# A change to a kernel

A Trainium2 kernel in raw Bass. Each change is traced through the code before it is run; then its result is given, and at the end why.

## The inputs

From the reference program:

~~~python
kernel_name = 'mk_prb_d1_jaxref_r4_9ba0bd'
~~~

The reference program's inputs, by name, type and shape:

~~~text
L0_attn_hidden_states: float32 [1, 2048, 512]
L0_attn_Wq: float32 [512, 384]
L0_attn_Wk: float32 [512, 384]
L0_attn_Wv: float32 [512, 768]
L0_attn_Wa: float32 [512, 6]
L0_attn_Wb: float32 [512, 6]
L0_attn_Wg: float32 [512, 768]
L0_attn_Wo: float32 [768, 512]
L0_attn_conv_wq: float32 [384, 4]
L0_attn_conv_wk: float32 [384, 4]
L0_attn_conv_wv: float32 [768, 4]
L0_attn_A_log: float32 [6]
L0_attn_dt_bias: float32 [6]
L0_attn_norm_weight: float32 [128]
L0_ffn_gate_cp: float32 [8134]
L0_ffn_up_cp: float32 [8134]
L0_ffn_down_cp: float32 [8134]
~~~

## The kernel

This version passes the check below. Parts that the changes do not touch are left out, as marked.

~~~python
import concourse.bass as bass
from concourse import mybir
from contextlib import ExitStack
import numpy as np
F32 = mybir.dt.float32
F16 = mybir.dt.float16
BF16 = mybir.dt.bfloat16
U8 = mybir.dt.uint8
ALU = mybir.AluOpType
ACT = mybir.ActivationFunctionType
T_ALL, D = 2048, 512
HB = D // 128
# ... lines 13 to 15 left out
NCH = ST // CH
NH, DK, DV = 6, 64, 128
NPAIR = NH // 2
KD, VD = NH * DK, NH * DV
TAPS = 4
NQK = 2 * KD // 128
NV = VD // 128
NBLK = NQK + NV
# ... lines 24 to 39 left out
    t = np.linspace(0.0, NCP - 1.0, n, dtype=np.float64)
    i = np.clip(np.floor(t).astype(np.int64), 0, NCP - 2)
    first = i.reshape(NCOL, 128)[:, 0]
    knot = (i.reshape(NCOL, 128) == first[:, None]).sum(axis=1)
    frac = (t.reshape(NCOL, 128)[:, 0] - first).astype(np.float32).reshape(128, NCR)
    step = (NCP - 1.0) / (n - 1)
    powers = np.stack([(np.arange(128) * step) ** k for k in range(4)])
    hi = powers.astype(np.float16)
    lo = (powers - hi).astype(np.float16)
    shift = np.arange(NCOL) - first
    cuts = [0] + [int(c) for c in np.nonzero(np.diff(shift))[0] + 1] + [NCOL]
    runs = [(a, b, int(first[a])) for a, b in zip(cuts[:-1], cuts[1:])]
    rows = np.arange(128, dtype=np.float32).reshape(128, 1)
    return runs, frac, knot.astype(np.float32), rows, np.concatenate([hi, lo, hi]).astype(np.float32)
class At:
    def __init__(self, reg, off):
        self.reg, self.off = reg, off
    def val(self, per, n):
        assert self.first() or self.off * per + n > 0
        return self.off * per + n if self.reg is None else self.reg * per + (self.off * per + n)
    def idx(self):
        return self.off if self.reg is None else self.reg + self.off
    def first(self):
        return self.reg is None and self.off == 0
class Steps:
    def __init__(self, per):
        self.per, self.n = per, 0
    def start(self, at):
        assert self.n in (0, self.per), (self.n, self.per)
        self.at, self.n = at, 0
    def next(self):
        self.n += 1
        return self.at.val(self.per, self.n)
def bank_uses():
# ... lines 74 to 82 stand in the diff
        order += [(2, ("D", c, 0)), (3, ("D", c, 1))] + [(4 + p, ("KQ", c, p)) for p in range(len(KQ_HEADS))]
    order += [(2, ("qsums",))]
    for k in range(NCH + 3):
        if k < NCH:
            order += [(2, ("X", k, 0)), (3, ("X", k, 1))]
        if 0 <= k - 1 < NCH:
            order += [(4, ("Y", k - 1)), (5, ("Z", k - 1, 0)), (6, ("Z", k - 1, 1))]
        if 0 <= k - 2 < NCH:
            order += [(7, ("X2", k - 2))]
        if 0 <= k - 3 < NCH:
            order += [(4, ("Z2", k - 3))]
    for c in range(NCH + 2):
        if c < NCH:
            order += [(2, ("KS", c, 0)), (3, ("KS", c, 1))]
        if c >= 2:
            order += [(7, ("WO", c - 2))]
        if c < NCH:
            order += [(4, ("U", c, 0)), (5, ("U", c, 1)), (6, ("QS", c, 0)), (7, ("QS", c, 1))]
        if 1 <= c <= NCH:
            order += [(5, ("OT", c - 1, 0)), (6, ("OT", c - 1, 1))]
        if c < NCH:
            order += [(4, ("dS", c)), (2, ("AU", c, 0)), (3, ("AU", c, 1))]
    per, table = [0] * 8, {}
    for bank, u in order:
        table[u] = (bank, per[bank])
        per[bank] += 1
    return table, per
class Preparation:
    def __init__(self, nc, A, scr, P, sb, sem, stage, spline, split):
        self.nc, self.A, self.scr, self.P = nc, A, scr, P
        self.stage = stage
        self.ab_stage = sb("ab_stage", [128, HB, 2 * NH])
        self.nw, self.nw_s = sb("nw", [128, 1]), sb("nw_s", [128, 1])
        n, k = 3 * NCR, 0
# ... lines 117 to 137 left out
        P = self.P
# ... lines 139 to 161 left out
    def load_small(self, sp):
        A, P, small_in = self.A, self.P, self.small_in
# ... lines 164 to 168 left out
        sp.dma_start(P.taps[:, NQK:NBLK, :], A.cwv.rearrange("(b p) t -> p b t", p=128)).then_inc(small_in, 16)
# ... lines 170 to 210 left out
        P = self.P
# ... lines 212 to 267 left out
    def constants(self, pool):
        P, const_made = self.P, self.const_made
# ... lines 270 to 290 left out
        made(g.memset(P.phalf[:], 0.5))
# ... lines 292 to 295 left out
def attend(nc, A, scr, P, nst=NST):
    uses, per = bank_uses()
    with ExitStack() as ctx:
# ... lines 299 to 302 left out
        NCHH = NCH * NH
# ... lines 304 to 313 left out
        BA = sb("BA", [128, 2, NCHH, CH])
        eg = sb("eg", [128, 2, NH, CH])
        Tbd = sb("Tbd", [128, NCHH, CH])
        W = sb("W", [128, NCHH, CH])
# ... lines 318 to 333 left out
        sums = sb("sums", [128, 4 * NCHH])
        rk2, cj, eq, nk, gam, ngam, suf, ks = (sb(n, [128, NCHH]) for n in
                                               ("rk2", "cj", "eq", "nk", "gam", "ngam", "suf", "ks"))
# ... lines 337 to 343 left out
        sq = BA[:, 1, :, :].rearrange("p (n a) c -> p n (a c)", n=NQK)
# ... lines 345 to 351 left out
        ab_ready, ab_exp, ab_ln, g_ready = sem("ab_ready"), sem("ab_exp"), sem("ab_ln"), sem("g_ready")
        dve_step, t32_step = sem("dve_step"), sem("t32_step")
        halo_used, raw_ready, cv_ready, silu_done, sq_ready = (
            sem("halo_used"), sem("raw_ready"), sem("cv_ready"), sem("silu_done"), sem("sq_ready"))
        dec_ready, nk_ready, ks_ready = sem("dec_ready"), sem("nk_ready"), sem("ks_ready")
        gm_ready, a_masked = sem("gm_ready"), sem("a_masked")
        taps_ready, tap_step, v_conv = sem("taps_ready"), sem("tap_step"), sem("v_conv")
# ... lines 359 to 363 left out
        prep = Preparation(nc, A, scr, P, sb, sem,
                           [BA[:, 0, NCHH // 2 * i:NCHH // 2 * (i + 1), :].rearrange("p i c -> p (i c)") for i in range(2)]
# ... lines 366 to 376 left out
        def ready(eng, u, s):
            b, n = uses[u]
            eng.wait_ge(done[b], s.val(per[b], n + 1))
# ... lines 380 to 384 left out
        def _(pe):
# ... lines 386 to 403 left out
            def decay_products(s):
                ps, f = claim(("ab",), s)
                for t in (NCH - 2, NCH - 1):
                    ready(pe, ("ln", t), s)
                for c in range(NCH):
                    for hb in range(HB):
                        ins = split_product(ps[:, 2 * NH * c:2 * NH * (c + 1)], P.wab_hi[:, hb, :], P.wab_lo[:, hb, :],
                                            x_hi[:, hb, CH * c:CH * c + CH], x_lo[:, hb, CH * c:CH * c + CH], True,
                                            hb == 0, hb == HB - 1)
                ins.then_inc(f, 1)
            def gate_products(s, c, h):
                ps, f = claim(("gate", c, h), s)
                col = 2 * KD + VD + 384 * h
                for hb in range(HB):
                    ins = split_product(ps[:, 0:384], P.w_hi[:, hb, col:col + 384], P.w_lo[:, hb, col:col + 384],
                                        x_hi[:, hb, CH * c:CH * c + CH], x_lo[:, hb, CH * c:CH * c + CH], True,
                                        hb == 0, hb == HB - 1)
                ins.then_inc(f, 1)
            def block_products(s, n):
                ps, f = claim(("blk", n), s)
                for hb in range(HB):
                    ins = split_product(ps[:], P.w_hi[:, hb, 128 * n:128 * n + 128], P.w_lo[:, hb, 128 * n:128 * n + 128],
                                        x_hi[:, hb, :], x_lo[:, hb, :], False, hb == 0, hb == HB - 1)
                ins.then_inc(f, 1)
            def norms(ps, col, s, which):
                for n in range(NPAIR * which, NPAIR * which + NPAIR):
                    pe.wait_ge(sq_ready, s.val(NQK, n + 1))
                    for c in range(NCH):
                        at = col + NH * c + 2 * (n % NPAIR)
                        ins = nc.tensor.matmul(ps[:, at:at + 2], square_of(n)[:, CH * c:CH * c + CH], P.pair[:], start=True, stop=True)
                return ins
            def token_sums(s):
                ps, f = claim(("sums",), s)
                pe.wait_ge(g_ready, s.val(1, 1))
                gv = g[:].rearrange("p c h -> p (c h)")
                for i, mask in enumerate((P.upto, P.after, P.ones)):
                    nc.tensor.matmul(ps[:, NCHH * i:NCHH * (i + 1)], mask[:], gv, start=True, stop=True)
                norms(ps, 3 * NCHH, s, 0).then_inc(f, 1)
            def query_sums(s):
                ps, f = claim(("qsums",), s)
# ... lines 444 to 450 stand in the diff
            def chunk_scores(s, c):
                pe.wait_ge(gm_ready, s.val(NCH, c + 1))
# ... lines 453 to 458 stand in the diff
                        rows = slice(DK * (h % 2), DK * (h % 2) + DK)
                        ins = nc.tensor.matmul(ps[:, 256 * k:256 * k + 256], kq[rows, h // 2, 0, CH * c:CH * c + CH],
                                               kq[rows, h // 2, :, CH * c:CH * c + CH], start=True, stop=True)
                    ins.then_inc(f, 1)
            def v_transposes(s, n):
                ps, f = claim(("vtr", n), s)
                pe.wait_ge(silu_done, s.val(NBLK, NQK + n + 1))
                for c in range(NCH):
                    ins = nc.tensor.transpose(ps[:, 128 * c:128 * c + 128], vT[:, n % 3, CH * c:CH * c + CH], P.ident[:])
                ins.then_inc(f, 1)
# ... lines 469 to 474 stand in the diff
                            for h in range(3):
                                i = ch(k, 2 * h + hf)
                                ins = nc.tensor.matmul(ps[:, 128 * h:128 * h + 128], BA[:, 0, i, :], Tbd[:, i, :], start=True, stop=True)
                            ins.then_inc(f, 1)
                    c = k - 1
                    if 0 <= c < NCH:
                        if c == 0:
                            pe.wait_ge(w_in, s.val(16 * NSUB, 16 * NSUB))
                        ps, f = claim(("Y", c), s)
                        for hf in range(2):
                            ready(pe, ("X", c, hf), s)
                        for h in range(NH):
                            ins = nc.tensor.matmul(ps[0:64, 64 * h:64 * h + 64], W[:, ch(c, h), 0:64],
                                                   eg[:, c % 2, h, 0:64], start=True, stop=True)
                        ins.then_inc(f, 1)
                        for hf in range(2):
                            ps, f = claim(("Z", c, hf), s)
                            for h in range(3):
                                i = 2 * h + hf
                                ins = nc.tensor.matmul(ps[:, 128 * h:128 * h + 128], eg[:, c % 2, i, :], W[:, ch(c, i), :], start=True, stop=True)
                            ins.then_inc(f, 1)
                    c = k - 2
                    if 0 <= c < NCH:
                        ps, f = claim(("X2", c), s)
                        ready(pe, ("Y", c), s)
                        for h in range(NH):
                            ins = nc.tensor.matmul(ps[:, 64 * h:64 * h + 64], BA[0:64, 0, ch(c, h), :],
                                                   T1[:, c % 2, h, :], start=True, stop=True)
                        ins.then_inc(f, 1)
                    c = k - 3
                    if 0 <= c < NCH:
                        ps, f = claim(("Z2", c), s)
                        ready(pe, ("X2", c), s)
                        for hf in range(2):
                            ready(pe, ("Z", c, hf), s)
# ... lines 510 to 520 left out
            def recur(s, c):
                if c >= 1:
                    ready(pe, ("dS", c - 1), s)
# ... lines 524 to 527 left out
                ready(pe, ("Z2", c), s)
                for hf in range(2):
                    ps, f = claim(("U", c, hf), s)
                    ready(pe, ("KS", c, hf), s)
# ... lines 532 to 539 left out
                for hf in range(2):
                    ready(pe, ("U", c, hf), s)
                for h in range(NH):
                    r = DK * (h % 2)
                    ins = nc.tensor.matmul(ps[r:r + DK, 128 * (h // 2):128 * (h // 2) + 128], ktok[:, c, DK * h:DK * h + DK],
                                           U[:, h, :], start=True, stop=True)
                ins.then_inc(f, 1)
                pe.wait_ge(a_masked, s.val(NCH, c + 1))
                for hf in range(2):
                    ps, f = claim(("AU", c, hf), s)
                    for h in range(hf, NH, 2):
                        ins = nc.tensor.matmul(ps[:, 128 * (h // 2):128 * (h // 2) + 128], BA[:, 1, ch(c, h), :], U[:, h, :], start=True, stop=True)
                    ins.then_inc(f, 1)
            def transpose_out(s, c):
                pe.wait_ge(og_ready, s.val(NCH, c + 1))
                for hf in range(2):
                    ps, f = claim(("OT", c, hf), s)
                    for h in range(3):
                        ins = nc.tensor.transpose(ps[:, 128 * h:128 * h + 128], O[:, c % 2, 2 * h + hf, :], P.ident[:])
                    ins.then_inc(f, 1)
            def project_out(s, c):
                ps, f = claim(("WO", c), s)
                for hf in range(2):
                    ready(pe, ("OT", c, hf), s)
                for h in range(NH):
                    ins = split_product(ps[:], P.wo_hi[:, h, :], P.wo_lo[:, h, :], og_hi[:, h, :], og_lo[:, h, :], True,
                                        h == 0, h == NH - 1)
                ins.then_inc(f, 1)
            def outputs_end(s, between):
                project_out(s, NCH - 2)
                between(0)
                transpose_out(s, NCH - 1)
                between(1)
                project_out(s, NCH - 1)
            def local(s, blocks):
                for n in blocks:
# ... lines 576 to 598 stand in the diff
            pe.wait_ge(prep.const_made, CONSTANTS)
            ln_transposes(s0, range(NCH))
            pe.wait_ge(prep.lo_done, 3)
            decay_products(s0)
            local(s0, range(NQK))
            pe.wait_ge(prep.lo_done, 9)
            with pe.Fori(0, nst - 1) as r:
                s, b = At(r, 1), At(r, 0)
                for c in range(NCH):
                    recur(b, c)
                    if c == 1:
                        ln_transposes(s, range(0, NCH // 2))
                    if c == 2:
                        ln_transposes(s, range(NCH // 2, NCH))
                decay_products(s)
                outputs_end(b, lambda n: block_products(s, n))
                local(s, range(2, NQK))
            b = At(None, nst - 1)
            for c in range(NCH):
                recur(b, c)
            outputs_end(b, lambda n: None)
        @block.vector
        def _(dve):
            steps = Steps(DVE_STEPS)
            t32 = Steps(T32_STEPS)
            v = nc.vector
            def ln_moments(s):
                dve.wait_ge(x_in, s.val(16, 16))
                for t in range(NCH):
                    v.bn_stats(stats[:, t, :], xb[:, t, :]).then_inc(ln_step, 1)
                dve.wait_ge(ln_step, s.val(LN_STEPS, NCH))
                def link_ln(ins, n):
                    ins.then_inc(ln_step, 1)
                    dve.wait_ge(ln_step, s.val(LN_STEPS, NCH + n))
# ... lines 633 to 656 left out
            def decays(s):
                filled(dve, ("ab",), s)
                ps, d = out_of(("ab",))
                v.tensor_copy(ab[:].rearrange("p c n -> p (c n)"), ps[:, 0:2 * NCHH]).then_inc(d, 1)
                ready(dve, ("ab",), s)
# ... lines 662 to 665 left out
            def decays_end(s):
# ... lines 667 to 671 left out
                v.tensor_tensor(g[:], z[:], P.nega[:].unsqueeze(1).broadcast_to([128, NCH, NH]), ALU.mult).then_inc(g_ready, 1)
            def convolve(s, blocks):
                for i in range(TAPS):
                    for n in blocks:
                        if i == 0:
                            dve.wait_ge(raw_ready, s.val(NBLK, n + 1))
                            if not (s.first() and n < 2):
                                dve.wait_ge(silu_done, s.val(NBLK, n - 1))
# ... lines 680 to 693 left out
            def token_scales(s):
                filled(dve, ("sums",), s)
                ps, d = out_of(("sums",))
                v.tensor_copy(sums[:], ps[:, 0:4 * NCHH]).then_inc(d, 1)
                ready(dve, ("sums",), s)
                link(v.reciprocal(rk2[:], sums[:, 3 * NCHH:4 * NCHH]))
# ... lines 700 to 704 left out
            def query_scales(s):
# ... lines 706 to 708 left out
                v.tensor_scalar(eq[:], ps[:, 0:NCHH], DK * EPS / W_SCALE ** 2, None, ALU.mult).then_inc(d, 1)
            def k_tokens(s, c):
                filled(dve, ("ktr", c), s)
                ps, d = out_of(("ktr", c))
                v.tensor_tensor(ktok[:, c, :].rearrange("p (h k) -> p h k", h=NH), ps[:, 0:KD].rearrange("p (h k) -> p h k", h=NH),
                                ks[:, NH * c:NH * c + NH].unsqueeze(2).broadcast_to([128, NH, DK]), ALU.mult).then_inc(d, 1)
            def scores(s, c):
                for hf in range(2):
                    ready(dve, ("D", c, hf), s)
                for p, heads in enumerate(KQ_HEADS):
                    u = ("KQ", c, p)
                    filled(dve, u, s)
                    ps, d = out_of(u)
                    for k, h in enumerate(heads):
                        ins = v.scalar_tensor_tensor(out=BA[:, :, ch(c, h), :],
                                                     in0=ps[:, 256 * k:256 * k + 256].rearrange("p (k c) -> p k c", k=2),
                                                     scalar=cj[:, ch(c, h):ch(c, h) + 1],
                                                     in1=E[:, h, :].unsqueeze(1).broadcast_to([128, 2, CH]),
                                                     op0=ALU.mult, op1=ALU.mult)
                    ins.then_inc(d, 1)
            def invert_blocks(s):
                t32.start(s)
                def chain(ins):
                    n = t32.next()
                    ins.then_inc(t32_step, 1)
                    dve.wait_ge(t32_step, n)
                if not s.first():
                    dve.wait_ge(t_out, s.val(16, 0))
                    dve.wait_ge(tt_out, s.val(16, 0))
                chain(v.memset(tin[:], 0.0))
                chain(v.memset(tin[:, 0:SUB * SUB:SUB + 1], 1.0))
                dve.wait_ge(b_in, s.val(16, 16))
                tv = tin[:].rearrange("p (i c) -> p i c", i=SUB)
                for j in range(SUB - 1):
                    n, m = SUB - 1 - j, j + 1
                    prod = tmp[:, 0:n * m].rearrange("p (i c) -> p i c", i=n)
                    chain(v.tensor_tensor(prod, bin_[:, SUB * j + j + 1:SUB * j + SUB].unsqueeze(2).broadcast_to([NINST, n, m]),
                                          tv[:, j, 0:m].unsqueeze(1).broadcast_to([NINST, n, m]), ALU.mult))
                    chain(v.tensor_tensor(tv[:, j + 1:SUB, 0:m], tv[:, j + 1:SUB, 0:m], prod, ALU.subtract))
                chain(v.tensor_copy(bin_[:].rearrange("p (c i) -> p c i", c=SUB), tin[:].rearrange("p (i c) -> p c i", i=SUB)))
            def heads3(ps):
                return ps[:, 0:HALF].rearrange("p (h d) -> p h d", h=3)
            def heads64(ps, lo_):
                return ps[lo_:lo_ + 64, 0:64 * NH].rearrange("p (h d) -> p h d", h=NH)
            def solve(s):
                for k in range(NCH + 3):
                    if k < NCH:
                        for hf in range(2):
                            filled(dve, ("X", k, hf), s)
                            ps, d = out_of(("X", k, hf))
                            v.tensor_tensor(eg[:, k % 2, hf:NH:2, :], heads3(ps),
                                            P.level32[:].unsqueeze(1).broadcast_to([128, 3, CH]), ALU.mult).then_inc(d, 1)
                    c = k - 1
                    if 0 <= c < NCH:
                        filled(dve, ("Y", c), s)
                        ps, d = out_of(("Y", c))
                        v.tensor_tensor(T1[:, c % 2, :, :], Tbd[0:64, NH * c:NH * c + NH, 0:64], heads64(ps, 0),
                                        ALU.subtract).then_inc(d, 1)
                        for hf in range(2):
                            filled(dve, ("Z", c, hf), s)
                            ps, d = out_of(("Z", c, hf))
                            ws = W[:, NH * c + hf:NH * c + NH:2, :]
                            v.tensor_tensor(ws, ws, heads3(ps), ALU.subtract).then_inc(d, 1)
                    c = k - 3
                    if 0 <= c < NCH:
                        filled(dve, ("Z2", c), s)
                        ps, d = out_of(("Z2", c))
                        for hf in range(2):
                            ready(dve, ("Z", c, hf), s)
                        w = W[0:64, NH * c:NH * c + NH, 64:128]
                        v.tensor_tensor(w, w, heads64(ps, 0), ALU.subtract).then_inc(d, 1)
            def right_sides(s, c):
                for hf in range(2):
                    u = ("KS", c, hf)
                    filled(dve, u, s)
                    ps, d = out_of(u)
                    for h in range(hf, NH, 2):
                        ins = v.scalar_tensor_tensor(out=Rr[:, h, :], in0=ps[:, 128 * (h // 2):128 * (h // 2) + 128],
                                                     scalar=ngam[:, ch(c, h):ch(c, h) + 1], in1=V[:, c, h, :],
                                                     op0=ALU.mult, op1=ALU.add)
                    ins.then_inc(d, 1)
# ... lines 790 to 797 left out
            def outputs(s, c):
                for hf in range(2):
                    ready(dve, ("QS", c, hf), s)
                    u = ("AU", c, hf)
                    filled(dve, u, s)
                    ps, d = out_of(u)
                    o = O[:, c % 2, hf:NH:2, :]
                    v.tensor_tensor(o, heads3(ps), o, ALU.add).then_inc(d, 1)
            def mean_squares(s, c):
                dve.wait_ge(ss_ready, s.val(NCH, c + 1))
                v.scalar_tensor_tensor(out=t6[:, c % 2, :], in0=ss[:, c % 2, :], scalar=1.0 / (DV * W_SCALE ** 2),
                                       in1=eq[:, NH * c:NH * c + NH], op0=ALU.mult, op1=ALU.add).then_inc(t6_ready, 1)
            def gated(s, c):
                dve.wait_ge(rn_ready, s.val(NCH, c + 1))
                for h in range(NH):
                    o = O[:, c % 2, h, :]
                    ins = v.scalar_tensor_tensor(out=o, in0=o, scalar=rn[:, c % 2, h:h + 1],
                                                 in1=gate[:, c, DV * h:DV * h + DV], op0=ALU.mult, op1=ALU.mult)
                ins.then_inc(og_ready, 1)
            def og_part(s, c):
                for hf in range(2):
                    dve.wait_ge(oghi_ready, s.val(2 * NCH, 2 * c + hf + 1))
                    ps, d = out_of(("OT", c, hf))
                    hs = slice(hf, NH, 2)
                    v.tensor_tensor(og_lo[:, hs, :], heads3(ps), og_hi[:, hs, :], ALU.subtract).then_inc(d, 1)
            def residual(s, c):
                u = ("WO", c)
                filled(dve, u, s)
                ps, d = out_of(u)
                dve.wait_ge(xr_in[c % 2], s.val(16 * NCH // 2, 16 * (c // 2 + 1)))
                v.scalar_tensor_tensor(out=xr[:, c % 2, :], in0=ps[:], scalar=W_SCALE ** -2, in1=xr[:, c % 2, :],
                                       op0=ALU.mult, op1=ALU.add).then_inc(d, 1)
            def local(s, first):
                for n in range(first, NQK, 2):
# ... lines 832 to 840 stand in the diff
                invert_blocks(s)
                solve(s)
            def recur(b, c, following=None):
                right_sides(b, c)
                if following is not None:
                    ln_moments(following)
                if c >= 1:
                    mean_squares(b, c - 1)
                if c >= 2:
                    residual(b, c - 2)
                if c >= 1:
                    gated(b, c - 1)
                state(b, c)
                if following is not None:
                    ln_apply(following)
                if c >= 1:
                    og_part(b, c - 1)
                outputs(b, c)
            def outputs_end(b):
                mean_squares(b, NCH - 1)
                gated(b, NCH - 1)
                residual(b, NCH - 2)
                og_part(b, NCH - 1)
            s0 = At(None, 0)
            steps.start(s0)
            ln_moments(s0)
            ln_apply(s0)
            for i in range(2):
                prep.piece_low(dve, i)
            prep.decay_weights_low(dve)
            xn_parts(s0, range(NCH))
            prep.piece_low(dve, 2)
            prep.piece_low(dve, 3)
            dve.wait_ge(prep.small_in, prep.SMALL)
# ... lines 875 to 883 left out
            local(s0, NQK)
# ... lines 885 to 905 left out
        def _(act):
# ... lines 907 to 921 left out
            def gates(s, c, h):
                if not s.first():
                    act.wait_ge(og_ready, s.val(NCH, 0))
                u = ("gate", c, h)
                filled(act, u, s)
                ps, d = out_of(u)
                sc.activation(gate[:, c, 384 * h:384 * h + 384], ps[:, 0:384], ACT.Silu, scale=1.0 / W_SCALE).then_inc(d, 1)
            def raw_out(s, n):
                u = ("blk", n)
                filled(act, u, s)
                ps, d = out_of(u)
                if not (s.first() and n < 3):
                    act.wait_ge(raw_ready, s.val(NBLK, n - 2))
                    if 3 <= n < NQK + 3:
                        act.wait_ge(cv_ready, s.val(NQK, n - 2))
                    else:
                        act.wait_ge(v_conv, s.val(NV, (n - 2 if n < 3 else n - NQK - 2)))
                sc.activation(raw[:, n % 3, TAPS - 1:], ps[:], ACT.Copy, scale=1.0 / W_SCALE).then_inc(d, 1)
            def v_taps(s, n):
                i = n - NQK
                act.wait_ge(raw_ready, s.val(NBLK, n + 1))
                act.wait_ge(silu_done, s.val(NBLK, n - 1))
                if i >= 2:
                    act.wait_ge(v_conv, s.val(NV, i - 1))
                else:
                    filled(act, ("D", NCH - 1, 1), s)
                    ready(act, ("KQ", NCH - 1, len(KQ_HEADS) - 1), s)
# ... lines 949 to 954 left out
            def v_tokens(s, n):
                u = ("vtr", n)
                filled(act, u, s)
                ps, d = out_of(u)
                if n == 0:
                    act.wait_ge(nk_ready, s.val(1, 1))
                for c in range(NCH):
                    ins = sc.activation(V[:, c, n, :], ps[:, 128 * c:128 * c + 128], ACT.Copy, scale=nk[:, ch(c, n):ch(c, n) + 1])
                ins.then_inc(d, 1)
            def silu(s, n):
                if n < NQK:
                    act.wait_ge(cv_ready, s.val(NQK, n + 1))
                    dst = kq[:, n % NPAIR, n // NPAIR, :]
                else:
                    act.wait_ge(v_conv, s.val(NV, n - NQK + 1))
                    dst = vT[:, n % 3, :]
                    if n - NQK >= 3:
                        filled(act, ("vtr", n - NQK - 3), s)
                sc.activation(dst, cv[:, n % 2, :], ACT.Silu).then_inc(silu_done, 1)
            def decay_exps(s):
                ready(act, ("sums",), s)
                tot = sums[:, 2 * NCHH:3 * NCHH].rearrange("p (c b r) -> p c b r", c=NCH, r=2)
                sc.activation(gam[:], sums[:, 0:NCHH], ACT.Exp).then_inc(dec_ready, 1)
                sc.activation(suf[:], sums[:, NCHH:2 * NCHH], ACT.Exp).then_inc(dec_ready, 1)
                for r in range(2):
                    rows = slice(DK * r, DK * r + DK)
                    sc.activation(gC[rows, :, :], tot[rows, :, :, r], ACT.Exp).then_inc(dec_ready, 1)
            def pair_exps(s, c):
                if c:
                    ready(act, ("KQ", c - 1, len(KQ_HEADS) - 1), s)
                for hf in range(2):
                    u = ("D", c, hf)
                    filled(act, u, s)
                    ps, d = out_of(u)
                    sc.activation(E[:, hf:NH:2, :], ps[:, 0:HALF].rearrange("p (h c) -> p h c", h=3), ACT.Exp).then_inc(d, 1)
            def local(s):
                for n in range(NQK):
                    raw_out(s, n)
                    if n == 1:
                        decays(s)
                    if s.first() and n >= 2:
                        prep.piece_high(act, n + 2)
                    if n >= 2:
                        silu(s, n - 2)
# ... lines 999 to 1006 stand in the diff
                    pair_exps(s, c)
# ... lines 1008 to 1023 stand in the diff
                    sc.activation(X2s[:, c % 2, :, :], ps[:, 0:64 * NH].rearrange("p (h c) -> p h c", h=NH), ACT.Copy).then_inc(d, 1)
            def q_state(s, c):
                for hf in range(2):
                    u = ("QS", c, hf)
                    filled(act, u, s)
                    ps, d = out_of(u)
                    for h in range(hf, NH, 2):
                        ins = sc.activation(O[:, c % 2, h, :], ps[:, 128 * (h // 2):128 * (h // 2) + 128], ACT.Copy,
                                            scale=gam[:, ch(c, h):ch(c, h) + 1])
                    ins.then_inc(d, 1)
            def updates(s, c):
                for hf in range(2):
                    u = ("U", c, hf)
                    filled(act, u, s)
                    ps, d = out_of(u)
                    sc.activation(U[:, hf:NH:2, :], ps[:, 0:HALF].rearrange("p (h d) -> p h d", h=3), ACT.Copy).then_inc(d, 1)
            def squares(s, c):
                if c:
                    act.wait_ge(ss_ready, s.val(NCH, c))
                for h in range(NH):
                    if h < 2:
                        ready(act, ("AU", c, h), s)
                    ins = sc.activation(junk[:, h, :], O[:, c % 2, h, :], ACT.Square, accum_out=ss[:, c % 2, h:h + 1])
                ins.then_inc(ss_ready, 1)
            def og_high(s, c):
                for hf in range(2):
                    u = ("OT", c, hf)
                    filled(act, u, s)
                    ps, _ = out_of(u)
                    sc.activation(og_hi[:, hf:NH:2, :], ps[:, 0:HALF].rearrange("p (h c) -> p h c", h=3),
                                  ACT.Copy).then_inc(oghi_ready, 1)
            def recur(b, c):
                updates(b, c)
# ... lines 1057 to 1090 left out
        def _(pool):
            g_ = nc.gpsimd
            def ln_scale(s):
                pool.wait_ge(ln_stats, s.val(1, 1))
                g_.tensor_tensor(out=rstd[:], in0=mv[:, :, 1], in1=P.mhalf[:, 0:NCH], op=ALU.pow).then_inc(ln_rstd, 1)
            def spill(s):
                for t in (NCH - 2, NCH - 1):
                    ready(pool, ("ln", t), s)
                pool.dma_start(scr.xh[s.idx()], x_hi[:].rearrange("p b c -> p (b c)")).then_inc(spilled, 16)
                pool.dma_start(scr.xl[s.idx()], x_lo[:].rearrange("p b c -> p (b c)")).then_inc(spilled, 16)
            def norm_scale(s, c):
                pool.wait_ge(t6_ready, s.val(NCH, c + 1))
                g_.tensor_tensor(out=rn[:, c % 2, :], in0=t6[:, c % 2, :], in1=P.mhalf[:, 0:NH], op=ALU.pow).then_inc(rn_ready, 1)
            def halo(s, n):
                ready(pool, ("blk", n), s)
                g_.tensor_tensor(out=raw[:, n % 3, 0:TAPS - 1], in0=P.halo[:, n, :], in1=P.zeros[:], op=ALU.add).then_inc(halo_used, 1)
                pool.wait_ge(halo_used, s.val(NBLK, n + 1))
                g_.tensor_tensor(out=P.halo[:, n, :], in0=raw[:, n % 3, ST:ST + TAPS - 1], in1=P.zeros[:], op=ALU.add).then_inc(raw_ready, 1)
            def add_taps(s, n):
                i = n - NQK
                tp, c = tap_products[i % 2], cv[:, n % 2, :]
                pool.wait_ge(taps_ready, s.val(NV, i + 1))
                g_.tensor_tensor(out=c, in0=c, in1=tp[:, 0, :], op=ALU.add).then_inc(tap_step, 1)
                g_.tensor_tensor(out=tp[:, 1, :], in0=tp[:, 1, :], in1=tp[:, 2, :], op=ALU.add).then_inc(tap_step, 1)
                pool.wait_ge(tap_step, s.val(2 * NV, 2 * i + 2))
                g_.tensor_tensor(out=c, in0=c, in1=tp[:, 1, :], op=ALU.add).then_inc(v_conv, 1)
            def square(s, n):
                pool.wait_ge(silu_done, s.val(NBLK, n + 1))
                src = kq[:, n % NPAIR, n // NPAIR, :]
                g_.tensor_tensor(out=square_of(n), in0=src, in1=src, op=ALU.mult).then_inc(sq_ready, 1)
            def masked_g(s, c):
                if c:
                    filled(pool, ("D", c - 1, 1), s)
                g_.tensor_tensor(out=gm[:], in0=P.upto[:].unsqueeze(1).broadcast_to([128, NH, CH]),
                                 in1=g[:, c, :].unsqueeze(2).broadcast_to([128, NH, CH]), op=ALU.mult).then_inc(gm_ready, 1)
            def mask_weights(s, c):
                ready(pool, ("KQ", c, len(KQ_HEADS) - 1), s)
                a = BA[:, 1, NH * c:NH * c + NH, :]
                g_.tensor_tensor(out=a, in0=a, in1=P.upto[:].unsqueeze(1).broadcast_to([128, NH, CH]),
                                 op=ALU.mult).then_inc(a_masked, 1)
# ... lines 1131 to 1156 stand in the diff
            ln_scale(s0)
            spill(s0)
            local(s0)
            pool.wait_ge(prep.coef_out, 12 * 16)
            g_.memset(Tbd[:], 0.0)
            g_.memset(W[:], 0.0).then_inc(prep.cleared, 1)
            with pool.Fori(0, nst - 1) as r:
                s, b = At(r, 1), At(r, 0)
                ln_scale(s)
                norm_scale(b, 0)
                norm_scale(b, 1)
                spill(s)
                for c in range(2, NCH):
                    norm_scale(b, c)
                g_.memset(W[:], 0.0)
                local(s)
            b = At(None, nst - 1)
            for c in range(NCH):
                norm_scale(b, c)
        @block.sync
        def _(sp):
            def load_x(s, b):
                if b is not None:
                    sp.wait_ge(v_conv, b.val(NV, NV))
                sp.dma_start(xb[:], x_v[s.idx()]).then_inc(x_in, 16)
            def load_residual(s, c):
                if not (s.first() and c < 2):
                    sp.wait_ge(y_out[c % 2], s.val(16 * NCH // 2, 16 * (c // 2)))
                sp.dma_start(xr[:, c % 2, :], xr_v[s.idx(), c]).then_inc(xr_in[c % 2], 16)
            def store_y(s, c):
                ready(sp, ("WO", c), s)
                sp.dma_start(y_v[s.idx(), c], xr[:, c % 2, :]).then_inc(y_out[c % 2], 16)
            def store_all(s):
                for c in range(NCH):
# ... lines 1191 to 1193 left out
            def exchange(s):
                ready(sp, ("KQ", NCH - 1, len(KQ_HEADS) - 1), s)
# ... lines 1196 to 1239 left out
DVE_STEPS = 3 * NQK + 5 + 2
# ... lines 1241 to 1500 left out
class Persistent:
    def __init__(self, sb):
# ... lines 1503 to 1505 left out
        self.taps, self.dtb, self.nega = sb("taps", [128, NBLK, TAPS]), sb("dtb", [128, NH]), sb("nega", [128, NH])
        self.ident, self.ones, self.after, self.upto, self.level32 = (
            sb(n, [128, 128]) for n in ("ident", "ones", "after", "upto", "level32"))
        self.pair = sb("pair", [128, 2])
        self.mhalf, self.phalf = sb("mhalf", [128, NCH * NH]), sb("phalf", [128, NCH * NH])
        self.S, self.halo, self.zeros = (
            sb("S", [128, NPAIR, DV]), sb("halo", [128, NBLK, TAPS - 1]), sb("zeros", [128, TAPS - 1]))
# ... lines 1513 to 1519 left out
        P = Persistent(sb)
# ... lines 1521 to 1538 left out
~~~

## The check

Each version is built for the chip and then run in the instruction-level simulator with its race detector on. The run must end, and the outputs must be finite and agree with the reference within bounds. A version can fail by a data race, a semaphore race, a deadlock, NaN or inf, wrong values, a read of memory that it has not written, or a refusal by the build. The simulator fills memory that was never written with NaN and refuses most reads of bytes that still belong to an earlier tile. The race detector takes semaphore waits and drains, with what follows from them, as order. Queue order serves between TensorE's matmuls and transposes, except in the row-tile case below; on another engine it does not order a compute instruction's write after an earlier compute instruction's read, whatever the distance. It also counts as data races, when nothing orders them, two engines on one PSUM bank and 32-partition quadrant, reads included; two matmuls from different row tiles of one tiling mode into one bank and quadrant; and two Pool instructions in which different Q7 cores both read or both write the same 16 partitions, the cores being counted from each operand's start partition. A wait on an engine's compute instruction covers its earlier compute instructions. Most reads of SBUF or PSUM bytes last written under another tensor's name are refused, padding included.

## Change 1, to the kernel above

~~~diff
--- before.py
+++ after.py
@@ -74,9 +74,9 @@
     order = []
     ring = [("ln", t) for t in range(NCH)] + [("ab",)]
     gates = [("gate", c, h) for c in range(NCH) for h in range(2)]
-    ring += [("blk", n) for n in range(NQK)] + gates[:4] + [("ktr", c) for c in range(NCH)]
+    ring += [("blk", n) for n in range(NQK)] + gates[:2] + [("ktr", c) for c in range(NCH)]
     for n in range(NV):
-        ring += [("blk", NQK + n)] + gates[4 + n:5 + n]
+        ring += [("blk", NQK + n)] + gates[2 + n:3 + n]
     ring += [("vtr", n) for n in range(NV)]
     order += [(i % 2, u) for i, u in enumerate(ring)] + [(2, ("sums",))]
     for c in range(NCH):
@@ -444,7 +444,6 @@
                 norms(ps, 0, s, 1).then_inc(f, 1)
             def k_transposes(s, c):
                 ps, f = claim(("ktr", c), s)
-                pe.wait_ge(silu_done, s.val(NBLK, NQK))
                 for b in range(NPAIR):
                     ins = nc.tensor.transpose(ps[:, 128 * b:128 * b + 128], kq[:, b, 0, CH * c:CH * c + CH], P.ident[:])
                 ins.then_inc(f, 1)
@@ -453,6 +452,8 @@
                 for hf in range(2):
                     ps, f = claim(("D", c, hf), s)
                     nc.tensor.matmul(ps[:, 0:HALF], P.after[:], gm[:, hf:NH:2, :], start=True, stop=True).then_inc(f, 1)
+                if c == 0:
+                    pe.wait_ge(silu_done, s.val(NBLK, NQK))
                 for p, heads in enumerate(KQ_HEADS):
                     ps, f = claim(("KQ", c, p), s)
                     for k, h in enumerate(heads):
@@ -469,6 +470,8 @@
             def solve(s):
                 pe.wait_ge(tbd_in, s.val(16 * NSUB, 16 * NSUB))
                 for k in range(NCH + 3):
+                    if 1 <= k < NV - 1:
+                        v_transposes(s, k + 1)
                     if k < NCH:
                         for hf in range(2):
                             ps, f = claim(("X", k, hf), s)
@@ -576,23 +579,22 @@
                     block_products(s, n)
                 if s.first():
                     pe.wait_ge(prep.lo_done, 5)
-                for i in range(4):
-                    if i == 2:
-                        token_sums(s)
+                for i in range(2):
                     gate_products(s, i // 2, i % 2)
-                for c in range(NCH):
-                    k_transposes(s, c)
+                token_sums(s)
                 for c in range(NCH):
                     chunk_scores(s, c)
+                    if c < NCH // 2:
+                        k_transposes(s, 2 * c)
+                        k_transposes(s, 2 * c + 1)
                 if s.first():
                     pe.wait_ge(prep.lo_done, 7)
                 for n in range(NV):
                     block_products(s, NQK + n)
                     if n == 0:
                         query_sums(s)
-                    if n < 4:
-                        gate_products(s, 2 + n // 2, n % 2)
-                for n in range(NV):
+                    gate_products(s, (n + 2) // 2, n % 2)
+                for n in range(2):
                     v_transposes(s, n)
                 solve(s)
             s0 = At(None, 0)
@@ -832,9 +834,10 @@
                     convolve(s, (n, n + 1))
                 token_scales(s)
                 for c in range(NCH):
-                    k_tokens(s, c)
-                for c in range(NCH):
                     scores(s, c)
+                    if c < NCH // 2:
+                        k_tokens(s, 2 * c)
+                        k_tokens(s, 2 * c + 1)
                 query_scales(s)
                 if s.first():
                     prep.spline_coefficients(dve)
@@ -999,8 +1002,6 @@
                 gates(s, 0, 0)
                 gates(s, 0, 1)
                 silu(s, NQK - 2)
-                gates(s, 1, 0)
-                gates(s, 1, 1)
                 silu(s, NQK - 1)
                 decay_exps(s)
                 for c in range(NCH):
@@ -1008,16 +1009,14 @@
                 for n in range(NV):
                     raw_out(s, NQK + n)
                     v_taps(s, NQK + n)
-                    if n < 4:
-                        gates(s, 2 + n // 2, n % 2)
+                    gates(s, (n + 2) // 2, n % 2)
                     if n >= 1:
                         silu(s, NQK + n - 1)
                 v_tokens(s, 0)
                 v_tokens(s, 1)
                 silu(s, NBLK - 1)
-                for n in range(2, NV):
-                    v_tokens(s, n)
                 for c in range(NCH):
+                    v_tokens(s, c + 2)
                     u = ("X2", c)
                     filled(act, u, s)
                     ps, d = out_of(u)
@@ -1131,26 +1130,26 @@
             def local(s):
                 for n in range(NQK):
                     halo(s, n)
+                    if n == 4:
+                        pool.wait_ge(g_ready, s.val(1, 1))
+                        masked_g(s, 0)
                     if n >= 2:
                         square(s, n - 2)
                 square(s, NQK - 2)
+                ready(pool, ("sums",), s)
+                g_.tensor_tensor(out=nk[:], in0=sums[:, 3 * NCHH:4 * NCHH], in1=P.phalf[:, 0:NCHH],
+                                 op=ALU.pow).then_inc(nk_ready, 1)
+                masked_g(s, 1)
                 square(s, NQK - 1)
-                pool.wait_ge(g_ready, s.val(1, 1))
-                masked_g(s, 0)
-                for c in range(NCH):
+                for c in range(1, NCH):
                     if c + 1 < NCH:
                         masked_g(s, c + 1)
-                    if c >= 1:
-                        mask_weights(s, c - 1)
+                    mask_weights(s, c - 1)
                 for n in range(NQK, NBLK + 1):
                     if n < NBLK:
                         halo(s, n)
                     if n > NQK:
                         add_taps(s, n - 1)
-                    if n == NQK + 2:
-                        ready(pool, ("sums",), s)
-                        g_.tensor_tensor(out=nk[:], in0=sums[:, 3 * NCHH:4 * NCHH], in1=P.phalf[:, 0:NCHH],
-                                         op=ALU.pow).then_inc(nk_ready, 1)
                 mask_weights(s, NCH - 1)
             s0 = At(None, 0)
             prep.constants(pool)
~~~

### Trace

1. Diff, hunk by hunk.
 - `bank_uses`: `ring` over PSUM banks 0 and 1. Two gate units instead of four precede `ktr`, and each of the six V blocks is followed by one gate.
 - `k_transposes`: drops `pe.wait_ge(silu_done, s.val(NBLK, NQK))`.
 - `chunk_scores`: gains that wait at `c == 0`, between D and KQ.
 - PE `solve`: issues `v_transposes(s, k + 1)` for 1 <= k < 5.
 - PE `local`: two gates, `token_sums`, scores interleaved with ktr, a gate after every V block, then vtr 0 and 1 only.
 - DVE `local`: `scores` interleaved with `k_tokens` (ktok, ks, cj, BA).
 - ACT `local`: gates(1,0) and (1,1) leave the q/k part, one gate per V block, v_tokens 2..5 move into the X2 loop.
 - Pool `local`: `masked_g(s, 0)` at n == 4, `nk` and `masked_g(s, 1)` before `square(s, NQK - 1)`.

2. Sizes. NH = 6 gives KD = 384, VD = 768, NQK = 6, NV = 6, NBLK = 12. `v_tokens(s, c + 2)` over NCH must reach 5, and `block_products` fills a whole 512-column bank in chunks of 128, so NCH = 4. `gates` has 8 units.

3. Does PE issue ring units in the table's order? New ring: ln 0-3 at indices 0..3, ab 4, blk0..5 at 5..10, gate(0,0) 11, gate(0,1) 12, ktr0..3 at 13..16. Then come blk6 17, gate(1,0) 18, blk7 19, gate(1,1) 20, blk8 21, gate(2,0) 22, blk9 23, gate(2,1) 24, blk10 25, gate(3,0) 26, blk11 27, gate(3,1) 28, vtr0..5 at 29..34. PE calls ktr as 0,1 then 2,3. Its V loop uses `(n + 2) // 2, n % 2`, giving (1,0),(1,1),(2,0),(2,1),(3,0),(3,1). vtr 0,1 follow, then k = 1..4 gives 2..5. The order agrees; the total is 35 before and after, 18 uses of bank 0 and 17 of bank 1.

4. Removed wait in `k_transposes`. ktr0 now comes after `chunk_scores(s, 0)`, where PE waits silu_done >= 6 before KQ. All later ktr issue behind that wait, so the kq read is covered.

5. Pool at n == 4. `masked_g(0)` writes gm, last read under that name by the previous step's D(3,1). `halo(s, 4)` has already waited `ready(pool, ("blk", 4), s)`, whose PE product follows those D matmuls, so that write is ordered after them. It needs g_ready while DVE still needs `halo(5)`. In the loop DVE's `local` runs its remaining convolves and then `token_scales` without a decay call between; the first step's lines 875-883 are left out, so the position of `decays_end` there cannot be read.

6. Pool after square(4). `ready(pool, ("sums",), s)` needs PE sums, which needs sq_ready 3 and g_ready; both are already given, and gate(0,1)'s bank predecessor blk5 is emptied by raw_out(5). `masked_g(1)` waits for D(0,1), issued ahead of PE's silu wait, so square(5) is not needed for it. nk's former readers, the previous v_tokens, are covered: ACT's done on vtr4 and vtr5 precedes the reuse of banks 1 and 0 by ln.

7. Score phase. PE: D(0), KQ(0), ktr0 (index 13, bank 1, predecessor gate(0,0)), ktr1, D(1), KQ(1), ktr2 (predecessor ktr0, emptied by k_tokens 0). DVE: scores(0), k_tokens 0 and 1, scores(1), k_tokens 2 and 3. No circle. The end of `token_scales` is left out, so how cj is ordered before `scores` is not visible; ks was already read straight after it.

8. V phase, with real bank numbers. ACT's loop is `raw_out(s, NQK + n)`, `v_taps`, `gates(s, (n + 2) // 2, n % 2)`, and for n >= 1 `silu(s, NQK + n - 1)`. V blocks now take odd indices 17..27, all bank 1, and gates take even indices 18..28, all bank 0.
 - n = 0: blk6 claims bank 1 after ktr3? Index 17's bank-1 predecessor is 15 (ktr2), and gate(1,0)'s is 16 (ktr3); both are emptied by DVE.
 - n = 2: blk8 needs blk7 emptied by raw_out(7), already issued at n = 1. Fine.
 - n = 4: raw_out(10), v_taps(10), gates(3,0), then silu(9).

9. What does silu(9) wait for? `if n - NQK >= 3: filled(act, ("vtr", n - NQK - 3), s)`: with n = 9 this is vtr0, since vT slot 9 % 3 = 0 still holds the data vtr0 must read. Only PE's vtr0 increment meets it.

10. Can PE reach vtr0 while ACT stands there? blk11 (27) needs blk10 (25), emptied by raw_out(10) at n = 4. gate(3,1) (28) needs gate(3,0) (26), emptied at n = 4 before silu(9). Both issue. Then `v_transposes(s, 0)` does `claim(("vtr", 0), s)`. Index 29 is bank 1, whose preceding use is index 27, blk11. blk11's emptying is `sc.activation(raw[...], ps[:], ACT.Copy, ...).then_inc(d, 1)` in raw_out(11), which ACT issues at n = 5, after silu(9).

11. Could `claim` not wait for that? Its body is left out, but `ready` uses `done[b]` with n + 1, and each unit's last consumer increments `d`; a claim of a bank has to follow the emptying of its last unit, or blk11 would be overwritten before raw_out reads it. So PE waits for raw_out(11), ACT waits for vtr0 before raw_out(11), and neither can move.

12. Check against the old ring, which must be free of this. Old indices: gates 11..14, ktr 15..18, blk6 19, ..., blk9 25, gate(3,1) 26, blk10 27, blk11 28, vtr0 29. vtr0's bank-1 predecessor was blk10, emptied by raw_out(10) at n = 4 before silu(9). The old chain had one unit of slack; the new pairing puts gate(3,1) between blk11 and vtr0 and moves blk11 into vtr0's bank.

13. Other engines cannot break the circle. Bank 1's done count for blk11 comes only from ACT, and the vtr0 fill only from PE. ACT's queue is strict FIFO, as the Trainium skill's PSUM page states, and a semaphore wait in ACT's program blocks what follows. PE's reordering pulls weight loads only, not a matmul past its wait.

14. Later places. v_tokens(c + 2) before X2(c) on ACT, and vtr(k + 1) before X(k) on PE: vtr2 (31) needs vtr0, emptied by v_tokens(0), so these would progress if reached.

15. Weighing. The circle PE claim(vtr0) -> ACT raw_out(11) -> ACT silu(9) -> PE vtr0 is certain on every schedule, in the first step already. The left-out cj and g_ready places are only possible concerns. The forecast is a deadlock.

Verdict before the run: it deadlocks (chance of passing: 3 in 100).

### Result

The version deadlocked.

~~~text
DeadlockException: Deadlock detected!
simulate(): machine quiescent with 29 timeline(s) still parked — deadlock:
  core 0 I-2618: parked on SemWait { wait: SyncWait { sync_type: semaphore, id: 102, ant_name: Some("full2"), wait_mode: sem_ge_imm, wait_value: Some(7), wait_reg: None }, receive_overhead_ns: 7 }
  core 0 I-3872: parked on SemWait { wait: SyncWait { sync_type: semaphore, id: 101, ant_name: Some("full1"), wait_mode: sem_ge_imm, wait_value: Some(15), wait_reg: None }, receive_overhead_ns: 8 }
  core 0 I-4684: parked on SemWait { wait: SyncWait { sync_type: semaphore, id: 109, ant_name: Some("done1"), wait_mode: sem_ge_imm, wait_value: Some(14), wait_reg: None }, receive_overhead_ns: 35 }
[cut]
~~~

## Trying a fix

Step 11's circle, from steps 9 and 10: done1 >= 14, the value that PE's claim of vtr0 needs too, is here Pool's `halo(11)` awaiting raw_out(11); full1 >= 15 is ACT's silu(9) awaiting vtr0. full2 >= 7 is DVE awaiting X(0,0). Each V silu must follow the next block's raw_out and still precede its v_taps.

~~~diff
--- before.py
+++ after.py
@@ -1009,8 +1009,9 @@
                 for n in range(NV):
                     raw_out(s, NQK + n)
+                    if n >= 2:
+                        silu(s, NQK + n - 2)
                     v_taps(s, NQK + n)
                     gates(s, (n + 2) // 2, n % 2)
-                    if n >= 1:
-                        silu(s, NQK + n - 1)
+                silu(s, NBLK - 2)
                 v_tokens(s, 0)
                 v_tokens(s, 1)
~~~

raw_out(11) now empties blk11 before silu(9), so PE can fill vtr0. gates(3,1) empties vtr1's bank before silu(10), and v_tokens(0) empties vtr2's before silu(11). v_taps(n) still finds silu(n - 2) ahead for its silu_done wait, and raw_out(n) needs v_conv only up to block n - 3. Left-out exchange code, cj ordering, or the loop's g_ready position may hide a second fault, but a pass is more likely. Chance of passing: 77 in 100.

The patched version failed with a data race.

~~~text
RaceCondition: Single-core race (core 0)
WRITE(eg) without proper synchronization with prior op READ(eg) which is Pool instruction #142, but this WRITE is only synchronized with Pool instructions through #141.
Prior Instruction I-4917 :  PL TensorTensor wait:S[taps_ready]>=R[Pool_tmp_4914] out=[dt.float32@cv_set:[[1024, 128], [1, 512]]] in=[dt.float32@cv_set:[[1024, 128], [1, 512]], dt.float32@eg_set:[[1536, 128], [1, 512]]] op=AluOpType.add  update:S[tap_step]++1
Current Instruction I-3474 : DVE TensorTensor wait:S[full2]>=R[DVE_tmp_3471] out=[dt.float32@eg_set:[[1536, 128], [256, 3], [1, 128]]] in=[dt.float32@bank2_set:[[512, 128], [1, 384]], dt.float32@level32_set:[[128, 128], [0, 3], [1, 128]]] op=AluOpType.mult  update:S[done2]++1
~~~

### A second try, on top of the first

The run shows the first try's cause and patch held: the deadlock is gone, and a fault it hid now shows. The DVE write, on full2 and done2 with `level32`, is `solve`'s write of `eg` from an X unit. Pool's read, on taps_ready and tap_step, is `add_taps` adding `tp[:, 0, :]`, a tap product kept in `eg`'s bytes. Before the change PE issued all six V transposes ahead of X(0,0). The sixth waits for silu(11), and that for v_conv(11), so every `add_taps` came first. Change 1 leaves only vtr0 and vtr1 there, which cover blocks 6 and 7. The first step is likely ordered through `prep.cleared`. A repair must order the `eg` write after all six; waiting on v_conv in DVE's `solve` keeps PE's new interleaving and covers ACT's product writes through taps_ready.

~~~diff
--- before.py
+++ after.py
@@ -754,4 +754,5 @@
                 return ps[lo_:lo_ + 64, 0:64 * NH].rearrange("p (h d) -> p h d", h=NH)
             def solve(s):
+                dve.wait_ge(v_conv, s.val(NV, NV))
                 for k in range(NCH + 3):
                     if k < NCH:
~~~

The wait puts every `add_taps` before the first `eg` write. It closes no circle: v_conv(11) needs v_taps(11), hence silu(9) and vtr0, which PE issues before `solve`. Later v_conv increments come after the counted ones on Pool. The remaining risk is another left-out alias, such as `T1` or `X2s` over `cv` or `vT`, whose order also rested on the early transposes; a pass remains more likely. Chance of passing: 74 in 100.

The patched version passed the check.

The runs confirm both causes; the patched version was not run on a chip. It cures both faults but orders more than needed. "Each V silu must follow the next block's raw_out" is false: only silu(9) had to move, behind raw_out(11), two blocks on. silu(6) to silu(8) give up their earlier places, and the first `eg` write its overlap with the last `add_taps`. The ordering through `prep.cleared` was guessed at left-out lines.

The second try's "cover blocks 6 and 7" is too narrow. The `silu_done` waits of vtr0 and vtr1 reach only those blocks, but vtr1's claim also waits for gate(3,1) to be emptied. ACT issues `gates(s, 3, 1)` after `silu(9)` and `v_taps(11)`, so X(0,0) was already ordered after the `add_taps` of blocks 6 to 9 and after `halo(11)`. The next Pool instruction is the first add of block 10, which fits the message's #142 after #141. Nor must the `eg` write follow all six: `eg` has 1536 elements per partition, room for one tap product of three 512-element rows, and blocks alternate between two. The place of the other product, which block 11 uses, is in left-out lines.

## Why change 1 failed

The first fault follows from two orders together: a bank's next unit waits for its previous one to be emptied, and each engine takes its waits in program order. Before the change blk10 held index 27, and `raw_out(10)` emptied it before `silu(9)`; blk11 was on bank 0. DVE's parked wait was only a consequence, since PE never issued X(0,0).

The second rule is that a write to reused bytes must be ordered after the last read under their former use. Issuing all the V transposes before the first X had supplied that order without a wait written for `eg`. Moving transposes into `solve` removed it, so something else has to supply it; here that is a wait on `v_conv`.

A chip would hang on the circle too: an unsatisfiable set of semaphore waits is what the Trainium skill's page on debugging hangs names as a usual cause.

The trace in hindsight. The forecast was right, by the real cause. Steps 9 to 11 decided it and hold, and step 12's old indices recount correctly.

Step 11 inferred the left-out body of `claim`; ACT's parked full1 >= 15, with vtr0 never filled, agrees with it. Steps 5 and 7 left the places of `decays_end` and the cj ordering open. The patched version keeps that code, so the check found no fault there. The trace missed the race on `eg`: step 14 asked whether the moved transposes progress, not which order their old place had supplied.

To carry over. When units are added to or moved in a ring of alternating PSUM banks, recompute each unit's predecessor in its bank. Then check that the engine emptying that predecessor does not first wait, earlier in its own program, for the new unit to be filled, directly or through another engine. When work is moved later, also ask which reuse of a buffer relied on the waits that it carried.
